# A change to a kernel

A Trainium2 kernel in Tile. Each change is traced through the code before it is run; then its result is given, and at the end why.

## The inputs

From the reference program:

~~~python
kernel_name = 'mk_gnn_preln_d1_gnn_r8_57709c'
_drawn_inputs = setup_inputs
def setup_inputs(seed: int=0):
    np.random.seed(seed)
    _w = jnp.asarray
    def _rec_inputs():
        import jax
        import jax.numpy as jnp
        _gk = jax.random.key(seed)
        x = -0.0003713 + 1 * jax.random.normal(jax.random.fold_in(_gk, 1), (12500, 128), jnp.float32)
        src = jax.random.randint(jax.random.fold_in(_gk, 2), (200000,), 0, 12500, jnp.int32)
        dst = jax.random.randint(jax.random.fold_in(_gk, 3), (200000,), 0, 12500, jnp.int32)
        _o = jnp.argsort(dst, stable=True)
        src = src[_o]
        dst = dst[_o]
        return (x, src, dst)
    x, src, dst = _rec_inputs()
    def _L0_gnn_setup():
        import jax, jax.numpy as jnp
        import numpy as np
        N, E, D, H = (12500, 75000, 128, 512)
        key = jax.random.key(seed)
        ks = jax.random.split(key, 9)
        s = 0.05
        return {'z': jax.random.normal(ks[0], (N, D), dtype=jnp.float32), 'edge_index': jax.random.randint(ks[1], (2, E), 0, N, dtype=jnp.int64), 'Wg': jax.random.normal(ks[2], (D, D), dtype=jnp.float32) * s, 'Ws': jax.random.normal(ks[3], (D, D), dtype=jnp.float32) * s, 'bg': jnp.zeros((D,), dtype=jnp.float32), 'W1': jax.random.normal(ks[4], (D, H), dtype=jnp.float32) * s, 'b1': jnp.zeros((H,), dtype=jnp.float32), 'W2': jax.random.normal(ks[5], (H, H), dtype=jnp.float32) * s, 'b2': jnp.zeros((H,), dtype=jnp.float32), 'W3': jax.random.normal(ks[6], (H, D), dtype=jnp.float32) * s, 'b3': jnp.zeros((D,), dtype=jnp.float32)}
    _L0_gnn_all = _L0_gnn_setup()
    _L0_gnn_in = {k: v for k, v in _L0_gnn_all.items() if k in ('Wg', 'Ws', 'bg', 'W1', 'b1', 'W2', 'b2', 'W3', 'b3')}
    del _L0_gnn_all
    return {'x': x, 'src': src, 'dst': dst, 'L0_gnn_Wg': _L0_gnn_in['Wg'], 'L0_gnn_Ws': _L0_gnn_in['Ws'], 'L0_gnn_bg': _L0_gnn_in['bg'], 'L0_gnn_W1': _L0_gnn_in['W1'], 'L0_gnn_b1': _L0_gnn_in['b1'], 'L0_gnn_W2': _L0_gnn_in['W2'], 'L0_gnn_b2': _L0_gnn_in['b2'], 'L0_gnn_W3': _L0_gnn_in['W3'], 'L0_gnn_b3': _L0_gnn_in['b3']}
def setup_inputs(seed=0):
    import zlib
    import numpy as np
    out = dict(_drawn_inputs(seed))
    spreads = {'L0_gnn_bg': (0.0, 0.1),
     'L0_gnn_b1': (0.0, 0.1),
     'L0_gnn_b2': (0.0, 0.1),
     'L0_gnn_b3': (0.0, 0.1)}
    factors = {}
    for name, (base, spread) in spreads.items():
        noise = np.random.default_rng([zlib.crc32(name.encode()), seed]).standard_normal(out[name].shape)
        drawn = base * np.exp(spread * noise) if base else spread * noise
        out[name] = jnp.asarray(drawn.astype(out[name].dtype))
    for name, factor in factors.items():
        out[name] = (out[name] * factor).astype(out[name].dtype)
    return out
~~~

## The kernel

This version passes the check below.

~~~python
from contextlib import ExitStack
import concourse.bass as bass
import concourse.tile as tile
from concourse import mybir
from concourse._compat import with_exitstack
F32 = mybir.dt.float32
BF16 = mybir.dt.bfloat16
I32 = mybir.dt.int32
U8 = mybir.dt.uint8
AF = mybir.ActivationFunctionType
ALU = mybir.AluOpType
AX = mybir.AxisListType
PSUM = bass.MemoryType.PSUM
P = 128
EPS = 1e-5
CPR = 16
BLK = 512
PIECE = 14
GRP = 8
NRAW = 10
RAW0 = 256
STEP = 40
AHEAD = 48
SLOW0 = 160
EACH = 72
TOGETHER = 4
LOADS = 32
LATE = 12
LEAD = 16
QUICK = 1376
WINDOWS = ((0, 144), (1496, 88), (1536, 56), (1552, 40))
W_RAW = 160
W_MAX = max(W_RAW, *(w for _, w in WINDOWS))
NCOPY = 4
GPIECE = 16
GAHEAD = 3
def windowed(ctx, tc, x, src, dst, Wg, Ws, bg, W1, b1, W2, b2, W3, b3, out, flag):
    nc = tc.nc
    N, D = x.shape
    (E,) = src.shape
    H = W1.shape[1]
    HM = H // P
    NT = -(-N // P)
    NP = NT * P
    ROW = CPR * P
    NROW = -(-E // ROW)
    FULL = E // ROW
    REST = E - FULL * ROW
    NCH = -(-E // P)
    LAST = E - (NCH - 1) * P
    NCOL = NROW * CPR
    RAW1 = RAW0 + NRAW * STEP
    per = N * P // E
    assert D == P and H % P == 0 and per * E == N * P and RAW0 % GRP == STEP % GRP == 0
    assert all(c % GRP == 0 for c, _ in WINDOWS) and RAW1 <= WINDOWS[1][0]
    def raw(c):
        return RAW0 <= c < RAW1 and (c - RAW0) % STEP < GRP
    slow, n = [], 0
    for c in range(SLOW0, NCH - 12):
        if raw(c):
            continue
        if n <= 0:
            slow.append(c)
            n = EACH
        else:
            n -= 1
    def first(w, span=per):
        return (span - w) // 2
    def window(c):
        if raw(c):
            return per * (c - c % GRP) + first(W_RAW, per * GRP), W_RAW
        w = [w for c0, w in WINDOWS if c0 <= c][-1]
        return per * c + first(w), w
    blocks, n = [], 0
    for w in [BLK] * (N // BLK - 1) + [BLK // 2] + [P] * 2 + [P - 16]:
        blocks.append((n, w))
        n += w
    blocks.append((n, N - n))
    assert 0 < N - n <= P
    dram = ctx.enter_context(tc.tile_pool(name="dram", bufs=1, space=bass.MemoryType.DRAM))
    const = ctx.enter_context(tc.tile_pool(name="const", bufs=1))
    raws = ctx.enter_context(tc.tile_pool(name="raws", bufs=1))
    rows_one = ctx.enter_context(tc.tile_pool(name="rows_one", bufs=4))
    rows_in = ctx.enter_context(tc.tile_pool(name="rows_in", bufs=AHEAD))
    ps_c = ctx.enter_context(tc.tile_pool(name="ps_c", bufs=1, space=PSUM))
    ps_a = ctx.enter_context(tc.tile_pool(name="ps_a", bufs=2, space=PSUM))
    ps_m = ctx.enter_context(tc.tile_pool(name="ps_m", bufs=3, space=PSUM))
    ps_b = ctx.enter_context(tc.tile_pool(name="ps_b", bufs=1, space=PSUM))
    ps_t = ctx.enter_context(tc.tile_pool(name="ps_t", bufs=1, space=PSUM))
    rsrc = const.tile([P, NRAW, GRP], I32, name="rsrc")
    rdst = const.tile([P, NRAW, GRP], I32, name="rdst")
    for t, a in ((rsrc, src), (rdst, dst)):
        a = a[RAW0 * P : RAW1 * P].rearrange("(u e) -> u e", u=NRAW)[:, : GRP * P]
        for u0, u1 in ((0, 1), (1, NRAW)):
            nc.sync.dma_start(t[:, u0:u1], a[u0:u1].rearrange("u (p k) -> p u k", p=P))
    jp = const.tile([P, P], I32, name="jp")
    nc.gpsimd.iota(jp, pattern=[[1, P]], base=0, channel_multiplier=-1)
    lane_i = const.tile([P, W_MAX], I32, name="lane_i")
    nc.gpsimd.iota(lane_i, pattern=[[1, W_MAX]], base=0, channel_multiplier=0)
    row_i = const.tile([P, NROW], I32, name="row_i")
    nc.gpsimd.iota(row_i, pattern=[[per * CPR, NROW]], base=0, channel_multiplier=0)
    q_i = const.tile([P, CPR], I32, name="q_i")
    nc.gpsimd.iota(q_i, pattern=[[per, CPR]], base=first(WINDOWS[0][1]), channel_multiplier=0)
    raw_rows = []
    for g in range(NRAW):
        t = raws.tile([P, GRP, D], F32, name=f"raw{g}")
        for j in range(GRP):
            nc.gpsimd.indirect_dma_start(
                out=t[:, j, :], out_offset=None, in_=x,
                in_offset=bass.IndirectOffsetOnAxis(ap=rsrc[:, g, j : j + 1], axis=0),
            )
        raw_rows.append(t)
    ident = const.tile([P, P], F32, name="ident")
    nc.vector.tensor_scalar(ident, jp, 0.0, None, op0=ALU.is_equal)
    ones = const.tile([P, P], BF16, name="ones")
    nc.vector.memset(ones, 1.0)
    eps = const.tile([P, 1], F32, name="eps")
    nc.vector.memset(eps, EPS)
    shared = ps_c.tile([P, BLK], F32, name="shared")
    lane, row_f = shared[:, :W_MAX], shared[:, W_MAX : W_MAX + NROW]
    stats_raw = shared[:, BLK - 2 * NRAW * GRP :].rearrange("p (s c) -> p s c", s=2)
    assert W_MAX + NROW + 2 * NRAW * GRP <= BLK
    nc.vector.tensor_copy(lane, lane_i)
    htab = dram.tile([NP, D], F32, name="htab")
    scol = const.tile([P, NCOL], I32, name="scol")
    dloc = const.tile([P, NCOL], F32, name="dloc")
    def spread(f, k):
        return f[:, :, None].to_broadcast([P, k, D])
    def centre(pool, xt, k, stats, bufs=2):
        nc.vector.tensor_reduce(stats[:, 0], xt, AX.X, ALU.add)
        nc.vector.scalar_tensor_tensor(xt, spread(stats[:, 0], k), -1.0 / D, xt, op0=ALU.mult, op1=ALU.add)
        sq = pool.tile([P, k, D], F32, name=f"sq{k}", bufs=bufs)
        nc.scalar.activation(sq, xt, AF.Square)
        nc.vector.tensor_reduce(stats[:, 1], sq, AX.X, ALU.add)
    def factors(stats):
        nc.scalar.activation(stats[:, 1], stats[:, 1], AF.Sqrt, bias=eps, scale=1.0 / D)
        nc.vector.reciprocal(stats[:, 1], stats[:, 1])
    def scale(h, xt, k, stats):
        nc.vector.scalar_tensor_tensor(h, xt, 0.0, spread(stats[:, 1], k), op0=ALU.max, op1=ALU.mult)
    with tc.tile_pool(name="setup", bufs=1) as sp, tc.tile_pool(name="ln", bufs=2) as ln:
        def indices(name, a, pad, keep):
            r = sp.tile([NROW, ROW], I32, name="idx_raw")
            nc.vector.memset(r, pad)
            even = FULL // 16 * 16
            for s0, s1 in ((0, even), (even, FULL)):
                if s1 > s0:
                    nc.scalar.dma_start(r[s0:s1, :], a[s0 * ROW : s1 * ROW].rearrange("(p e) -> p e", e=ROW))
            nc.scalar.dma_start(r[FULL : FULL + 1, :REST], a[FULL * ROW : E].rearrange("(p e) -> p e", p=1))
            rf = sp.tile([NROW, ROW], F32, name="idx_f")
            nc.vector.tensor_copy(rf, r)
            for q0 in range(0, CPR, 4):
                p = ps_m.tile([P, 4, P], F32, name="pm")
                for q in range(4):
                    nc.tensor.transpose(p[:, q, :NROW], rf[:, (q0 + q) * P : (q0 + q + 1) * P], ident[:NROW, :NROW])
                keep(q0, p[:, :, :NROW].rearrange("p q r -> p r q"))
        def by_row(t):
            return t.rearrange("p (r q) -> p r q", q=CPR)
        def keep_src(q0, p):
            nc.vector.tensor_copy(by_row(scol)[:, :, q0 : q0 + 4], p)
        def keep_dst(q0, p):
            nc.vector.tensor_tensor(
                by_row(dloc)[:, :, q0 : q0 + 4], p, by_row(low)[:, :, q0 : q0 + 4], op=ALU.subtract
            )
        pieces = [(0, 4), (4, PIECE - 4)] + [(t, min(PIECE, NT - t)) for t in range(PIECE, NT, PIECE)]
        for i, (t0, k) in enumerate(pieces):
            xt = ln.tile([P, PIECE, D], F32, name="xt", bufs=3)
            whole = min(N - t0 * P, k * P) // P
            rest = min(N - t0 * P, k * P) - whole * P
            if rest:
                nc.vector.memset(xt[:, whole, :], 0.0)
            nc.sync.dma_start(xt[:, :whole, :], x[t0 * P : (t0 + whole) * P, :].rearrange("(t p) d -> p t d", p=P))
            if rest:
                nc.sync.dma_start(xt[:rest, whole, :], x[(t0 + whole) * P : N, :])
            if i == 1:
                indices("src", src, 0, keep_src)
            stats = ps_a.tile([P, BLK], F32, name="agg")[:, : 2 * k].rearrange("p (s t) -> p s t", s=2)
            xt = xt[:, :k]
            centre(ln, xt, k, stats)
            factors(stats)
            h = ln.tile([P, PIECE, D], F32, name="h")
            scale(h[:, :k], xt, k, stats)
            nc.sync.dma_start(htab[t0 * P : (t0 + k) * P, :].rearrange("(t p) d -> p t d", p=P), h[:, :k])
        low = sp.tile([P, NCOL], F32, name="low")
        nc.vector.tensor_copy(row_f, row_i)
        nc.vector.tensor_tensor(
            by_row(low), row_f[:, :, None].to_broadcast([P, NROW, CPR]), q_i[:, None, :].to_broadcast([P, NROW, CPR]),
            op=ALU.add,
        )
        for c0, w in WINDOWS[1:]:
            v = low[:, c0:]
            nc.vector.tensor_scalar(v, v, float(first(w) - window(c0 - 1)[0] + per * (c0 - 1)), None, op0=ALU.add)
        indices("dst", dst, 2 * N, keep_dst)
        steps, at = (t[:, RAW0:RAW1].rearrange("p (u k) -> p u k", k=STEP) for t in (dloc, low))
        nc.vector.scalar_tensor_tensor(
            steps[:, :, :GRP], rdst, float(first(WINDOWS[0][1]) - first(W_RAW, per * GRP)),
            at[:, :, :1].to_broadcast([P, NRAW, GRP]), op0=ALU.add, op1=ALU.subtract,
        )
    wg = const.tile([P, D], F32, name="wg")
    nc.scalar.dma_start(wg, Wg)
    ws = const.tile([P, D], F32, name="ws")
    nc.scalar.dma_start(ws, Ws)
    w1 = const.tile([P, H], F32, name="w1")
    nc.scalar.dma_start(w1, W1)
    w2 = const.tile([P, HM, H], F32, name="w2")
    nc.scalar.dma_start(w2, W2.rearrange("(k p) f -> p k f", p=P))
    w3 = const.tile([P, HM, D], F32, name="w3")
    nc.scalar.dma_start(w3, W3.rearrange("(k p) f -> p k f", p=P))
    bgc = const.tile([P, 1], F32, name="bgc")
    nc.scalar.dma_start(bgc, bg.rearrange("(p o) -> p o", o=1))
    b1c = const.tile([P, HM], F32, name="b1c")
    b2c = const.tile([P, HM], F32, name="b2c")
    for m in range(HM):
        nc.scalar.dma_start(b1c[:, m : m + 1], b1[m * P : (m + 1) * P].rearrange("(p o) -> p o", o=1))
        nc.scalar.dma_start(b2c[:, m : m + 1], b2[m * P : (m + 1) * P].rearrange("(p o) -> p o", o=1))
    b3c = const.tile([P, 1], F32, name="b3c")
    nc.scalar.dma_start(b3c, b3.rearrange("(p o) -> p o", o=1))
    total = const.tile([1, len(blocks)], F32, name="total")
    ed = ctx.enter_context(tc.tile_pool(name="ed", bufs=3))
    ml = ctx.enter_context(tc.tile_pool(name="ml", bufs=2))
    rows_t, ohs, acc = {}, {}, {}
    class pe:
        def matmul(*a, **k):
            tc.keep_in_program_order(nc.tensor.matmul(*a, **k))
        def transpose(*a, **k):
            tc.keep_in_program_order(nc.tensor.transpose(*a, **k))
    def flat(t):
        return t.rearrange("p a b -> p (a b)")
    def sp_dma(*a):
        tc.keep_in_program_order(nc.sync.dma_start(*a))
    def gather(c):
        r = rows_in.tile([P, D], F32, name="rows")
        nc.gpsimd.indirect_dma_start(
            out=r, out_offset=None, in_=htab,
            in_offset=bass.IndirectOffsetOnAxis(ap=scol[:, c : c + 1], axis=0),
        )
        rows_t[c] = r
    ROWB = 4 * D
    hbytes = htab.rearrange("n d -> (n d)").bitcast(U8)
    at_i = const.tile([len(slow), P], I32, name="at_i")
    for i, c in enumerate(slow):
        nc.scalar.dma_start(at_i[i : i + 1, :], src[c * P : (c + 1) * P].rearrange("(o p) -> o p", o=1))
    place = const.tile([len(slow), P], I32, name="place")
    nc.vector.tensor_scalar(place, at_i, float(ROWB), None, op0=ALU.mult)
    class act:
        def activation(*a, **k):
            tc.keep_in_program_order(nc.scalar.activation(*a, **k))
        def copy(*a):
            tc.keep_in_program_order(nc.scalar.copy(*a))
    def row_loads():
        for i, c in enumerate(slow):
            r = rows_one.tile([P, D], F32, name="srows")
            rows_t[c] = r
            rb = r.bitcast(U8)
            for p0 in range(0, P, LOADS):
                loads, vs = nc.values_load_multi_w_load_instructions(
                    place[i : i + 1, p0 : p0 + LOADS], engines=[mybir.EngineType.SP], min_val=0,
                    max_val=(N - 1) * ROWB,
                    skip_runtime_bounds_check_because="src holds rows of x, as the indirect DMAs take it to",
                )
                for ld in loads:
                    tc.keep_in_program_order(ld)
                for p, v in enumerate(vs, p0):
                    sp_dma(rb[p : p + 1, :], hbytes[bass.ds(v, ROWB)].rearrange("(o b) -> o b", o=1))
                    if (p + 1) % TOGETHER == 0:
                        yield
    def raw_stats(i):
        return stats_raw[:, :, i * GRP : (i + 1) * GRP]
    def raw_scaled(i):
        h = raw_rows[i]
        scale(h, h, GRP, raw_stats(i))
        for j in range(GRP):
            rows_t[RAW0 + i * STEP + j] = h[:, j]
    OHS = 4
    PITCH = WINDOWS[0][1] + per * (GRP - 1)
    oh_bufs = [const.tile([P, GRP, PITCH], F32, name=f"oh{i}") for i in range(OHS)]
    oh_w = [WINDOWS[0][1]] * OHS
    for t in oh_bufs:
        nc.vector.memset(t, 0.0)
    counts = {}
    def onehot(g):
        k = min(GRP, NCH - g * GRP)
        lo, w = window(g * GRP)
        is_raw = raw(g * GRP)
        oh = ed.tile([P, GRP, W_RAW], F32, name="ohr", bufs=2) if is_raw else oh_bufs[g % OHS]
        if not is_raw and w < oh_w[g % OHS]:
            nc.vector.memset(oh[:, :, w : oh_w[g % OHS]], 0.0)
            oh_w[g % OHS] = w
        nc.vector.tensor_tensor(
            oh[:, :k, :w], lane[:, None, :w].to_broadcast([P, k, w]),
            dloc[:, g * GRP : g * GRP + k][:, :, None].to_broadcast([P, k, w]), op=ALU.is_equal,
        )
        ohs[g] = oh
        step, n = (oh.shape[2], w) if is_raw else (PITCH - per, w + per * (k - 1))
        cnt = ed.tile([P, PITCH], BF16, name="cnt", bufs=16)
        part, row, col = oh.ap
        shifted = bass.AP(tensor=oh.tensor, offset=oh.offset, ap=[part, [col[0], n], [step * col[0], k]])
        with nc.allow_low_precision(reason="whole numbers up to the chunks of a group"):
            nc.vector.tensor_reduce(cnt[:, :n], shifted, AX.X, ALU.add)
        counts[g] = (lo, n, cnt)
    reach = [[] for _ in blocks]
    for c in range(NCH):
        lo, w = window(c)
        for b, (n, m) in enumerate(blocks):
            if lo < n + m and lo + w > n:
                reach[b].append(c)
    rds = {}
    def count(b):
        n, m = blocks[b]
        dg = flat(ps_m.tile([P, 4, P], F32, name="pm"))
        groups = sorted({c // GRP for c in reach[b]})
        for g in groups:
            lo, w, cnt = counts[g]
            a0, a1 = max(lo, n), min(lo + w, n + m)
            pe.matmul(
                dg[:, a0 - n : a1 - n], ones, cnt[:, a0 - lo : a1 - lo], start=(g == groups[0]), stop=(g == groups[-1]),
                skip_group_check=True,
            )
        rd = ml.tile([P, BLK], F32, name="rd", bufs=3)
        nc.vector.tensor_scalar(rd[:, :m], dg[:, :m], 1.0, None, op0=ALU.max)
        nc.vector.tensor_reduce(total[:, b : b + 1], dg[:1, :m], AX.X, ALU.add)
        nc.vector.reciprocal(rd[:, :m], rd[:, :m])
        rds[b] = rd
    across = [[c for c in reach[b] if c in reach[b + 1]] for b in range(len(blocks) - 1)] + [[]]
    inside = [[c for c in cs if c not in across[b] and (b == 0 or c not in across[b - 1])] for b, cs in enumerate(reach)]
    assert all(sum(c in cs for cs in across + inside) == 1 for c in range(NCH))
    edge = {}
    def edge_span(b):
        spans = [window(c) for c in across[b]]
        return min(lo for lo, _ in spans), max(lo + w for lo, w in spans)
    def add(c):
        rows, oh = rows_t.pop(c), ohs[c // GRP][:, c % GRP]
        lo, w = window(c)
        b = min(b for b, cs in enumerate(reach) if c in cs)
        n, m = blocks[b]
        if c in across[b]:
            e0, e1 = edge_span(b)
            if c == across[b][0]:
                edge[b] = ps_b.tile([P, BLK], F32, name="edge")
            pe.matmul(
                edge[b][:, lo - e0 : lo - e0 + w], rows, oh[:, :w], start=(c == across[b][0]),
                stop=(c == across[b][-1]), skip_group_check=True,
            )
            if c == across[b][-1]:
                sums = ed.tile([P, BLK], F32, name="sums", bufs=2)
                act.copy(sums[:, : e1 - e0], edge.pop(b)[:, : e1 - e0])
                edges[b] = sums
            return
        a0, a1 = max(lo, n), min(lo + w, n + m)
        if b not in acc:
            acc[b] = ps_a.tile([P, BLK], F32, name="agg")
            start = True
        else:
            start = False
        pe.matmul(
            acc[b][:, a0 - n : a1 - n], rows, oh[:, a0 - lo : a1 - lo], start=start,
            stop=(c == inside[b][-1] and not across[b]), skip_group_check=True,
        )
    edges = {}
    def merge(b):
        e0, e1 = edge_span(b)
        sums = edges.pop(b)
        for i in (b, b + 1):
            n, m = blocks[i]
            a0, a1 = max(e0, n), min(e1, n + m)
            new = i not in acc
            if new:
                acc[i] = ps_a.tile([P, BLK], F32, name="agg")
            pe.matmul(
                acc[i][:, a0 - n : a1 - n], ident, sums[:, a0 - e0 : a1 - e0], start=new, stop=(i == b),
                skip_group_check=True,
            )
    owns, hTs, xss, stores = {}, {}, {}, []
    def own(s):
        n0 = s * BLK
        n = min(BLK, N - n0)
        k = -(-n // P)
        hb = ml.tile([P, BLK // P, D], F32, name="hb", bufs=2)
        sp_dma(hb[:, :k], htab[n0 : n0 + k * P, :].rearrange("(t p) d -> p t d", p=P))
        owns[s] = hb
    def own_turned(s):
        k = -(-min(BLK, N - s * BLK) // P)
        hb = owns.pop(s)
        pt = ps_t.tile([P, BLK // P, P], F32, name="pt")
        for t in range(k):
            pe.transpose(pt[:, t, :], hb[:, t, :], ident)
        hT = ml.tile([P, BLK], F32, name="hT")
        act.copy(hT[:, : k * P], pt[:, :k, :].rearrange("p t n -> p (t n)"))
        hTs[s] = hT
    def own_part(b):
        n0, n = blocks[b]
        whole = n // P
        if n == BLK:
            xb = ml.tile([P, BLK // P, D], F32, name="xb")
        else:
            xb = ml.tile([P, -(-n // P), D], F32, name=f"xs{b}", bufs=1)
        if whole:
            sp_dma(xb[:, :whole, :], x[n0 : n0 + whole * P, :].rearrange("(t p) d -> p t d", p=P))
        if n > whole * P:
            sp_dma(xb[: n - whole * P, whole, :], x[n0 + whole * P : n0 + n, :])
        xss[b] = xb
    h0s, h1s, h2s, h3s = {}, {}, {}, {}
    def costs(b):
        n = blocks[b][1]
        return n, 4 * (n / 2400 + 0.003), 0.5 + n / 1200
    def wide(b):
        return (P, 2) if blocks[b][1] <= P else (BLK, 1)
    def part0(b):
        n, mm, hop = costs(b)
        s, off = divmod(blocks[b][0], BLK)
        if n == BLK:
            own_part(b)
        yield 0, 0
        mT = ml.tile([P, BLK], F32, name="mT")
        nc.vector.tensor_tensor(mT[:, :n], acc[b][:, :n], rds.pop(b)[:, :n], op=ALU.mult)
        yield mm, 0
        p0 = flat(ps_m.tile([P, 4, P], F32, name="pm"))
        pe.matmul(p0[:, :n], ws, hTs[s][:, off : off + n], start=True, stop=False)
        yield mm, n / 90
        pe.matmul(p0[:, :n], wg, mT[:, :n], start=False, stop=True)
        h0s[b] = ml.tile([P, BLK], F32, name="h0")
        act.activation(h0s[b][:, :n], p0[:, :n], AF.Relu, bias=bgc)
    def part1(b, spread):
        n, mm, hop = costs(b)
        size, bufs = wide(b)
        h0, h1s[b] = h0s.pop(b), ml.tile([P, HM, size], F32, name=f"h1_{size}", bufs=bufs)
        for m in range(HM):
            if spread and m > 1:
                yield 0, 0
            yield mm, hop if m == 0 else 0
            p1 = flat(ps_m.tile([P, 4, P], F32, name="pm"))
            pe.matmul(p1[:, :n], w1[:, m * P : (m + 1) * P], h0[:, :n], start=True, stop=True)
            act.activation(h1s[b][:, m, :n], p1[:, :n], AF.Tanh, bias=b1c[:, m : m + 1])
    def part2(b):
        n, mm, hop = costs(b)
        size, bufs = wide(b)
        h1, h2s[b] = h1s.pop(b), ml.tile([P, HM, size], F32, name=f"h2_{size}", bufs=bufs)
        for m in range(HM):
            p2 = flat(ps_m.tile([P, 4, P], F32, name="pm"))
            for kk in range(HM):
                yield mm, hop if m == 0 and kk == HM - 1 else 0
                pe.matmul(
                    p2[:, :n], w2[:, kk, m * P : (m + 1) * P], h1[:, kk, :n], start=(kk == 0), stop=(kk == HM - 1)
                )
            act.activation(h2s[b][:, m, :n], p2[:, :n], AF.Tanh, bias=b2c[:, m : m + 1])
    def part3(b):
        n, mm, hop = costs(b)
        h2 = h2s.pop(b)
        p3 = flat(ps_m.tile([P, 4, P], F32, name="pm"))
        for kk in range(HM):
            yield mm, hop if kk == HM - 1 else 0
            pe.matmul(p3[:, :n], w3[:, kk, :], h2[:, kk, :n], start=(kk == 0), stop=(kk == HM - 1))
        h3s[b] = ml.tile([P, BLK], F32, name="h3", bufs=1)
        act.activation(h3s[b][:, :n], p3[:, :n], AF.Identity, bias=b3c)
    def part4(b):
        n0, (n, mm, hop) = blocks[b][0], costs(b)
        k, whole = -(-n // P), n // P
        rest = n - whole * P
        xb, h3 = xss.pop(b), h3s.pop(b)
        yield k * 0.225, hop
        po = ps_t.tile([P, BLK // P, P], F32, name="pt")
        for t in range(k):
            r = min(P, n - t * P)
            pe.transpose(po[:r, t, :], h3[:, t * P : t * P + r], ident)
        o = ml.tile([P, BLK // P, D], F32, name="o")
        if whole:
            nc.vector.tensor_tensor(o[:, :whole], po[:, :whole], xb[:, :whole], op=ALU.add)
            stores.append((at, out[n0 : n0 + whole * P, :].rearrange("(t p) d -> p t d", p=P), o[:, :whole, :]))
        if rest:
            nc.vector.tensor_tensor(o[:rest, whole], po[:rest, whole], xb[:rest, whole], op=ALU.add)
            stores.append((at, out[n0 + whole * P : n0 + n, :], o[:rest, whole, :]))
    def one_by_one(*parts):
        for part in parts:
            yield from part()
    def layers(b, before):
        part = lambda f, *a: lambda: f(*a)
        last = [] if before is None else [part(part3, before), part(part4, before)]
        if reach[b][-1] + LEAD < QUICK:
            return one_by_one(
                part(part0, b), *last[:1], part(part1, b, True), *last[1:], part(part2, b)
            )
        return one_by_one(
            *last, part(part0, b), part(part1, b, False), part(part2, b), part(part3, b), part(part4, b)
        )
    order = [c for c in range(NCH) if not raw(c) and c not in slow]
    loading = row_loads()
    work, done, nxt, behind = [], 0, 0, 0
    ngrp = -(-NCH // GRP)
    span = BLK // per
    now = at = 0
    def store(upto):
        while stores and stores[0][0] <= upto:
            sp_dma(*stores.pop(0)[1:])
    def soonest():
        two = work[: 2 if len(work) > 1 and work[1][3] < work[0][3] and work[0][4] else 1]
        return min(two, key=lambda w: max(w[2], now), default=None)
    def go_on(w):
        nonlocal now
        if w:
            now = max(now, w[2]) + w[1]
            w[1:4] = *next(w[0], (None, 0)), w[3] + 1
            w[2] += now
            if w[1] is None:
                work.remove(w)
    own(0)
    own(1)
    own_turned(0)
    onehot(0)
    onehot(1)
    counted = 0
    for c in range(NCH):
        g = c // GRP
        at = c
        store(c if c >= QUICK else c - LATE)
        if c % GRP == 0 and g + 2 < ngrp:
            onehot(g + 2)
            if raw((g + 2) * GRP):
                raw_scaled(((g + 2) * GRP - RAW0) // STEP)
            if 2 <= g < 2 + NRAW:
                centre(ed, raw_rows[g - 2], GRP, raw_stats(g - 2), bufs=1)
            if g == 2 + NRAW:
                factors(stats_raw)
        while c % GRP == GRP // 2 and counted < len(blocks) and reach[counted][-1] // GRP <= g + (c >= QUICK):
            count(counted)
            counted += 1
        while nxt < len(order) and nxt < behind + AHEAD:
            gather(order[nxt])
            nxt += 1
        if not raw(c) and c not in slow:
            behind += 1
            batch = behind * P // (EACH * TOGETHER)
            if behind > SLOW0 - 3 * EACH and batch > (behind - 1) * P // (EACH * TOGETHER):
                next(loading, 0)
        if c >= QUICK:
            there = 7.5 + 1.251 * (NRAW * GRP + order.index(c)) if c not in slow else 0
            while soonest() and max(now, soonest()[2]) < there:
                go_on(soonest())
            now = max(now, there) + 0.27
        add(c)
        lead = LEAD if c < QUICK else 2
        if done < len(blocks) and (c - lead if across[done] else c) >= reach[done][-1]:
            if across[done]:
                merge(done)
            quick = reach[done][-1] + LEAD >= QUICK
            before = done - 1 if done and reach[done - 1][-1] + LEAD < QUICK else None
            work.append([layers(done, before), 0, 0, 0, quick and blocks[done][1] <= P])
            done += 1
        if c % span == span - 10 and (c // span + 1) * BLK < N:
            own_turned(c // span + 1)
            if (c // span + 2) * BLK < N:
                own(c // span + 2)
        if c < QUICK:
            if c % 2 == 0:
                go_on(work[0] if work else None)
        if c == QUICK:
            for b, (_, n) in enumerate(blocks):
                if n < BLK:
                    own_part(b)
    while soonest():
        go_on(soonest())
        store(NCH)
    seen = const.tile([1, 1], F32, name="seen")
    nc.vector.tensor_reduce(seen, total, AX.X, ALU.add)
    nc.vector.tensor_scalar(flag, seen, float(E), None, op0=ALU.not_equal)
def general(ctx, tc, x, src, dst, Wg, Ws, bg, W1, b1, W2, b2, W3, b3, out):
    nc = tc.nc
    N, D = x.shape
    (E,) = src.shape
    H = W1.shape[1]
    HM = H // P
    assert D == P and H % P == 0
    NT = -(-N // P)
    NP = NT * P
    TAIL = N - (NT - 1) * P
    NR = NP + P
    ROW = CPR * P
    NROW = -(-E // ROW)
    FULL = E // ROW
    REST = E - FULL * ROW
    NGROUP = -(-E // (NCOPY * P))
    assert NROW <= P and NT <= P and TAIL < P and REST
    dram = ctx.enter_context(tc.tile_pool(name="g_dram", bufs=1, space=bass.MemoryType.DRAM))
    const = ctx.enter_context(tc.tile_pool(name="g_const", bufs=1))
    keep = ctx.enter_context(tc.tile_pool(name="g_keep", bufs=1))
    htab = dram.tile([NP, D], F32, name="htab")
    agg = [dram.tile([NR, D], F32, name=f"agg{j}") for j in range(NCOPY)]
    jp = const.tile([P, P], I32, name="jp")
    nc.gpsimd.iota(jp, pattern=[[1, P]], base=0, channel_multiplier=-1)
    ident = const.tile([P, P], F32, name="ident")
    nc.vector.tensor_scalar(ident, jp, 0.0, None, op0=ALU.is_equal)
    before = const.tile([P, P], F32, name="before")
    nc.vector.tensor_scalar(before, jp, 0.0, None, op0=ALU.is_lt)
    lane_i = const.tile([P, P], I32, name="lane_i")
    nc.gpsimd.iota(lane_i, pattern=[[1, P]], base=0, channel_multiplier=0)
    lane = const.tile([P, P], BF16, name="lane")
    nc.vector.tensor_copy(lane, lane_i)
    spare_i = const.tile([P, 1], I32, name="spare_i")
    nc.gpsimd.iota(spare_i, pattern=[[1, 1]], base=NP, channel_multiplier=1)
    spare = const.tile([P, 1], F32, name="spare")
    nc.vector.tensor_copy(spare, spare_i)
    eps = const.tile([P, 1], F32, name="eps")
    nc.vector.memset(eps, EPS)
    pieces = [(t, min(GPIECE, NT - t)) for t in range(0, NT, GPIECE)]
    xs = []
    for i, (t0, nt) in enumerate(pieces):
        xt = keep.tile([P, nt, D], F32, name=f"x{i}")
        rows = min(N - t0 * P, nt * P)
        whole = rows // P
        if rows < nt * P:
            nc.vector.memset(xt[:, whole, :], 0.0)
        nc.sync.dma_start(xt[:, :whole, :], x[t0 * P : (t0 + whole) * P, :].rearrange("(t p) d -> p t d", p=P))
        if rows < nt * P:
            nc.sync.dma_start(xt[:TAIL, whole, :], x[(t0 + whole) * P : N, :])
        xs.append(xt)
    cols_pool = tc.tile_pool(name="g_cols", bufs=1)
    cols = cols_pool.__enter__()
    setup = tc.tile_pool(name="g_setup", bufs=1)
    sp = setup.__enter__()
    raw = {}
    for name, a, pad in (("src", src, 0), ("dst", dst, N)):
        r = sp.tile([NROW, ROW], I32, name=f"{name}_raw")
        nc.vector.memset(r, pad)
        even = FULL // 16 * 16
        for lo, hi in ((0, even), (even, FULL)):
            if hi > lo:
                nc.scalar.dma_start(r[lo:hi, :], a[lo * ROW : hi * ROW].rearrange("(p e) -> p e", e=ROW))
        nc.scalar.dma_start(r[FULL : FULL + 1, :REST], a[FULL * ROW : E].rearrange("(p e) -> p e", p=1))
        raw[name] = r
    wg = const.tile([P, D], F32, name="wg")
    nc.scalar.dma_start(wg, Wg)
    ws = const.tile([P, D], F32, name="ws")
    nc.scalar.dma_start(ws, Ws)
    w1 = const.tile([P, H], F32, name="w1")
    nc.scalar.dma_start(w1, W1)
    w2 = const.tile([P, HM, H], F32, name="w2")
    nc.scalar.dma_start(w2, W2.rearrange("(k p) f -> p k f", p=P))
    w3 = const.tile([P, HM, D], F32, name="w3")
    nc.scalar.dma_start(w3, W3.rearrange("(k p) f -> p k f", p=P))
    bgc = const.tile([P, 1], F32, name="bgc")
    nc.scalar.dma_start(bgc, bg.rearrange("(p o) -> p o", o=1))
    b1c = const.tile([P, HM], F32, name="b1c")
    b2c = const.tile([P, HM], F32, name="b2c")
    for m in range(HM):
        nc.scalar.dma_start(b1c[:, m : m + 1], b1[m * P : (m + 1) * P].rearrange("(p o) -> p o", o=1))
        nc.scalar.dma_start(b2c[:, m : m + 1], b2[m * P : (m + 1) * P].rearrange("(p o) -> p o", o=1))
    b3r = const.tile([P, D], F32, name="b3r")
    nc.scalar.dma_start(b3r, bass.AP(tensor=b3.tensor, offset=b3.offset, ap=[[0, P], [1, D]]))
    ZC = NR * D // P // 9
    zero = sp.tile([P, ZC], F32, name="zero")
    nc.gpsimd.memset(zero, 0.0)
    for j in range(NCOPY):
        flat = agg[j].rearrange("(p r) d -> p (r d)", p=P)
        nc.sync.dma_start(
            flat.rearrange("p (i c) -> p i c", c=ZC), zero[:, None, :].to_broadcast([P, 9, ZC])
        )
    NCOL = NROW * CPR
    dcol = cols.tile([P, NROW, CPR], F32, name="dcol")
    scol = cols.tile([P, NROW, CPR], I32, name="scol")
    ps_tr = tc.tile_pool(name="g_ps_tr", bufs=2, space=PSUM)
    pst = ps_tr.__enter__()
    for name, col in (("src", scol), ("dst", dcol)):
        rf = sp.tile([NROW, ROW], F32, name=f"{name}_f", tag="rf")
        nc.vector.tensor_copy(rf, raw[name])
        for q0 in range(0, CPR, 4):
            p = pst.tile([P, 4, P], F32, name="tr")
            for q in range(4):
                nc.tensor.transpose(p[:, q, :NROW], rf[:, (q0 + q) * P : (q0 + q + 1) * P], ident[:NROW, :NROW])
            nc.vector.tensor_copy(col[:, :, q0 : q0 + 4], p[:, :, :NROW].rearrange("p q r -> p r q"))
    dcol = dcol.rearrange("p r q -> p (r q)")
    scol = scol.rearrange("p r q -> p (r q)")
    to_spare = cols.tile([P, NCOL], F32, name="to_spare")
    nc.vector.tensor_scalar(to_spare, dcol, -1.0, spare, op0=ALU.mult, op1=ALU.add)
    dint = sp.tile([P, NCOL], I32, name="dint")
    nc.vector.tensor_copy(dint, dcol)
    part = sp.tile([P, NCOL], I32, name="part")
    nc.vector.tensor_scalar(part, dint, P - 1, None, op0=ALU.bitwise_and)
    dlow = cols.tile([P, NCOL], BF16, name="dlow")
    nc.vector.tensor_copy(dlow, part)
    part2 = sp.tile([P, NCOL], I32, name="part2", tag="part")
    nc.vector.tensor_scalar(part2, dint, 7, None, op0=ALU.logical_shift_right)
    dhigh = cols.tile([P, NCOL], BF16, name="dhigh")
    nc.vector.tensor_copy(dhigh, part2)
    hT = []
    with tc.tile_pool(name="g_ln", bufs=2) as ln:
        for i, (t0, nt) in enumerate(pieces):
            st = ln.tile([P, GPIECE, 6], F32, name="st")
            mv = ln.tile([P, GPIECE, 2], F32, name="mv")
            for t in range(nt):
                nc.vector.bn_stats(st[:, t, :], xs[i][:, t, :])
                nc.vector.bn_aggr(mv[:, t, :], st[:, t, :])
            rstd = ln.tile([P, GPIECE], F32, name="rstd")
            shift = ln.tile([P, GPIECE], F32, name="shift")
            nc.scalar.activation(rstd[:, :nt], mv[:, :nt, 1], AF.Sqrt, bias=eps)
            nc.vector.reciprocal(rstd[:, :nt], rstd[:, :nt])
            nc.vector.scalar_tensor_tensor(
                shift[:, :nt], mv[:, :nt, 0], -1.0, rstd[:, :nt], op0=ALU.mult, op1=ALU.mult
            )
            h = ln.tile([P, GPIECE, D], F32, name="h")
            for t in range(nt):
                nc.scalar.activation(
                    h[:, t, :], xs[i][:, t, :], AF.Relu, bias=shift[:, t : t + 1], scale=rstd[:, t : t + 1]
                )
            nc.sync.dma_start(htab[t0 * P : (t0 + nt) * P, :].rearrange("(t p) d -> p t d", p=P), h[:, :nt, :])
            ht = keep.tile([P, nt * P], F32, name=f"hT{i}")
            for a in range(0, nt, 4):
                k = min(4, nt - a)
                p = pst.tile([P, 4, P], F32, name="tr")
                for t in range(k):
                    nc.tensor.transpose(p[:, t, :], h[:, a + t, :], ident)
                nc.vector.tensor_copy(ht[:, a * P : (a + k) * P], p[:, :k, :].rearrange("p t n -> p (t n)"))
            hT.append(ht)
            nc.vector.tensor_tensor(
                xs[i], xs[i], b3r[:, None, :].to_broadcast([P, nt, D]), op=ALU.add
            )
    ps_tr.__exit__(None, None, None)
    setup.__exit__(None, None, None)
    rdeg = keep.tile([P, NT], F32, name="rdeg")
    G = NCOPY
    with (
        tc.tile_pool(name="g_ed", bufs=2) as ed,
        tc.tile_pool(name="g_ed_in", bufs=GAHEAD + 1) as ed_in,
        tc.tile_pool(name="g_ps_b", bufs=2, space=PSUM) as ps_b,
        tc.tile_pool(name="g_ps_s", bufs=2, space=PSUM) as ps_s,
        tc.tile_pool(name="g_ps_d", bufs=1, space=PSUM) as ps_d,
    ):
        deg = ps_d.tile([P, NT], F32, name="deg")
        def gather(g):
            rows = ed_in.tile([P, G, D], F32, name="rows")
            for j in range(G):
                c = g * G + j
                nc.gpsimd.indirect_dma_start(
                    out=rows[:, j, :], out_offset=None, in_=htab,
                    in_offset=bass.IndirectOffsetOnAxis(ap=scol[:, c : c + 1], axis=0),
                )
            return rows
        def add(g, rows):
            cs = slice(g * G, (g + 1) * G)
            across = ps_b.tile([P, G, P], F32, name="across")
            for j in range(G):
                c = g * G + j
                nc.tensor.transpose(across[:, j, :], dcol[:, c : c + 1].to_broadcast([P, P]), ident)
            same = ed.tile([P, G, P], F32, name="same")
            nc.vector.tensor_tensor(
                same, across, dcol[:, cs][:, :, None].to_broadcast([P, G, P]), op=ALU.is_equal
            )
            dup = ed.tile([P, G, P], F32, name="dup")
            nc.vector.tensor_tensor(dup, same, before[:, None, :].to_broadcast([P, G, P]), op=ALU.mult)
            cnt = ed.tile([P, G], F32, name="cnt")
            nc.vector.tensor_reduce(cnt, dup, AX.X, ALU.add)
            off = ed.tile([P, G], F32, name="off")
            nc.vector.scalar_tensor_tensor(off, cnt, 0.0, to_spare[:, cs], op0=ALU.is_gt, op1=ALU.mult)
            idx = ed.tile([P, G], I32, name="idx", bufs=4)
            nc.vector.tensor_tensor(idx, off, dcol[:, cs], op=ALU.add)
            sums = ps_s.tile([P, G, D], F32, name="sums")
            for j in range(G):
                nc.tensor.matmul(sums[:, j, :], same[:, j, :], rows[:, j, :], start=True, stop=True)
            sums_sb = ed.tile([P, G, D], F32, name="sums_sb", bufs=4)
            nc.scalar.copy(sums_sb, sums)
            for j in range(G):
                nc.gpsimd.indirect_dma_start(
                    out=agg[j], out_offset=bass.IndirectOffsetOnAxis(ap=idx[:, j : j + 1], axis=0),
                    in_=sums_sb[:, j, :], in_offset=None, compute_op=ALU.add,
                )
            low = ed.tile([P, G, P], BF16, name="low")
            nc.vector.tensor_tensor(
                low, dlow[:, cs][:, :, None].to_broadcast([P, G, P]),
                lane[:, None, :].to_broadcast([P, G, P]), op=ALU.is_equal,
            )
            high = ed.tile([P, G, NT], BF16, name="high")
            nc.vector.tensor_tensor(
                high, dhigh[:, cs][:, :, None].to_broadcast([P, G, NT]),
                lane[:, None, :NT].to_broadcast([P, G, NT]), op=ALU.is_equal,
            )
            for j in range(G):
                nc.tensor.matmul(
                    deg, low[:, j, :], high[:, j, :],
                    start=(g == 0 and j == 0), stop=(g == NGROUP - 1 and j == G - 1),
                )
        ahead = [gather(g) for g in range(min(GAHEAD, NGROUP))]
        for g in range(NGROUP):
            if g + GAHEAD < NGROUP:
                ahead.append(gather(g + GAHEAD))
            add(g, ahead.pop(0))
        nc.vector.tensor_scalar(rdeg, deg, 1.0, None, op0=ALU.max)
        nc.vector.reciprocal(rdeg, rdeg)
    cols_pool.__exit__(None, None, None)
    with (
        tc.tile_pool(name="g_ml_in", bufs=3) as ml_in,
        tc.tile_pool(name="g_ml", bufs=2) as ml,
        tc.tile_pool(name="g_ps_t", bufs=2, space=PSUM) as ps_t,
        tc.tile_pool(name="g_ps_m", bufs=4, space=PSUM) as ps_m,
        tc.tile_pool(name="g_ps_o", bufs=2, space=PSUM) as ps_o,
    ):
        for t0 in range(0, NT, 4):
            k = min(4, NT - t0)
            n = k * P
            i, a = divmod(t0, GPIECE)
            parts = ml_in.tile([P, NCOPY, 4, D], F32, name="parts")
            for j in range(NCOPY):
                q = nc.sync if j % 2 == 0 else nc.scalar
                q.dma_start(
                    parts[:, j, :k, :], agg[j][t0 * P : (t0 + k) * P, :].rearrange("(t p) d -> p t d", p=P)
                )
            mean = ml.tile([P, 4, D], F32, name="mean")
            nc.vector.tensor_tensor(mean[:, :k], parts[:, 0, :k], parts[:, 1, :k], op=ALU.add)
            other = ml.tile([P, 4, D], F32, name="other")
            nc.vector.tensor_tensor(other[:, :k], parts[:, 2, :k], parts[:, 3, :k], op=ALU.add)
            nc.vector.tensor_tensor(mean[:, :k], mean[:, :k], other[:, :k], op=ALU.add)
            nc.vector.tensor_tensor(
                mean[:, :k], mean[:, :k], rdeg[:, t0 : t0 + k][:, :, None].to_broadcast([P, k, D]), op=ALU.mult
            )
            pt = ps_t.tile([P, 4, P], F32, name="pt")
            for t in range(k):
                nc.tensor.transpose(pt[:, t, :], mean[:, t, :], ident)
            mT = ml.tile([P, 4 * P], F32, name="mT")
            nc.vector.tensor_copy(mT[:, :n], pt[:, :k, :].rearrange("p t n -> p (t n)"))
            p0 = ps_m.tile([P, 4 * P], F32, name="pm")
            nc.tensor.matmul(p0[:, :n], ws, hT[i][:, a * P : a * P + n], start=True, stop=False)
            nc.tensor.matmul(p0[:, :n], wg, mT[:, :n], start=False, stop=True)
            h0 = ml.tile([P, 4 * P], F32, name="h0")
            nc.scalar.activation(h0[:, :n], p0[:, :n], AF.Relu, bias=bgc)
            h1 = ml.tile([P, HM, 4 * P], F32, name="h1")
            for m in range(HM):
                p1 = ps_m.tile([P, 4 * P], F32, name="pm")
                nc.tensor.matmul(p1[:, :n], w1[:, m * P : (m + 1) * P], h0[:, :n], start=True, stop=True)
                nc.scalar.activation(h1[:, m, :n], p1[:, :n], AF.Tanh, bias=b1c[:, m : m + 1])
            h2 = ml.tile([P, HM, 4 * P], F32, name="h2")
            for m in range(HM):
                p2 = ps_m.tile([P, 4 * P], F32, name="pm")
                for kk in range(HM):
                    nc.tensor.matmul(
                        p2[:, :n], w2[:, kk, m * P : (m + 1) * P], h1[:, kk, :n],
                        start=(kk == 0), stop=(kk == HM - 1),
                    )
                nc.scalar.activation(h2[:, m, :n], p2[:, :n], AF.Tanh, bias=b2c[:, m : m + 1])
            po = ps_o.tile([P, 4, D], F32, name="po")
            for t in range(k):
                for kk in range(HM):
                    nc.tensor.matmul(
                        po[:, t, :], h2[:, kk, t * P : (t + 1) * P], w3[:, kk, :],
                        start=(kk == 0), stop=(kk == HM - 1),
                    )
            o = ml.tile([P, 4, D], F32, name="o")
            nc.vector.tensor_tensor(o[:, :k], po[:, :k], xs[i][:, a : a + k, :], op=ALU.add)
            whole = min(k, (N - t0 * P) // P)
            nc.sync.dma_start(
                out[t0 * P : (t0 + whole) * P, :].rearrange("(t p) d -> p t d", p=P), o[:, :whole, :]
            )
            if whole < k:
                nc.sync.dma_start(out[(t0 + whole) * P : N, :], o[:TAIL, whole, :])
@with_exitstack
def gnn_kernel(ctx: ExitStack, tc: tile.TileContext, *args):
    nc = tc.nc
    keep = ctx.enter_context(tc.tile_pool(name="flags", bufs=1))
    flag = keep.tile([1, 1], I32, name="flag")
    with ExitStack() as inner:
        windowed(inner, tc, *args, flag)
    outside = nc.values_load(flag, min_val=0, max_val=P)
    with tc.If(outside > 0):
        with ExitStack() as inner:
            general(inner, tc, *args)
_INS = [
    "x", "src", "dst", "L0_gnn_Wg", "L0_gnn_Ws", "L0_gnn_bg", "L0_gnn_W1", "L0_gnn_b1",
    "L0_gnn_W2", "L0_gnn_b2", "L0_gnn_W3", "L0_gnn_b3",
]
_OUTS = [((12500, 128), "float32")]
def kernel(**inputs):
    import numpy as _np
    import concourse.bacc as _bacc
    import concourse.tile as _tile
    from concourse import mybir as _mybir
    from concourse.bass_utils import run_bass_kernel_spmd as _run
    nc = _bacc.Bacc("TRN2", target_bir_lowering=False, num_devices=1)
    arrays, args = {}, []
    for name in _INS:
        a = _np.ascontiguousarray(inputs[name])
        arrays[f"in_{name}_dram"] = a
        args.append(nc.dram_tensor(f"in_{name}_dram", a.shape, _mybir.dt.from_np(a.dtype), kind="ExternalInput").ap())
    for i, (shape, dtype) in enumerate(_OUTS):
        dt = _mybir.dt.from_np(_np.dtype(dtype))
        args.append(nc.dram_tensor(f"out_{i}_dram", shape, dt, kind="ExternalOutput").ap())
    with _tile.TileContext(nc) as tc:
        gnn_kernel(tc, *args)
    r = _run(nc, [arrays], core_ids=[0])
    got = tuple(r.results[0][f"out_{i}_dram"] for i in range(len(_OUTS)))
    return got[0]
~~~

## The check

Each version is built for the chip and then run in the instruction-level simulator with its race detector on. The run must end, and the outputs must be finite and agree with the reference within bounds. A version can fail by a data race, a semaphore race, a deadlock, NaN or inf, wrong values, a read of memory that it has not written, or a refusal by the build. The simulator fills memory that was never written with NaN and refuses most reads of bytes that still belong to an earlier tile. Tile gives a tile its slot at its first write; tiles of one tag take their slots in the order in which the code first writes them, while other ready work may be reordered; a deadlock over slots is found when the kernel is built.

## Change 1, to the kernel above

~~~diff
--- before.py
+++ after.py
@@ -27,7 +27,7 @@
 LOADS = 32
 LATE = 12
 LEAD = 16
-QUICK = 1376
+QUICK = 1312
 WINDOWS = ((0, 144), (1496, 88), (1536, 56), (1552, 40))
 W_RAW = 160
 W_MAX = max(W_RAW, *(w for _, w in WINDOWS))
@@ -130,7 +130,10 @@
         nc.vector.tensor_reduce(stats[:, 0], xt, AX.X, ALU.add)
         nc.vector.scalar_tensor_tensor(xt, spread(stats[:, 0], k), -1.0 / D, xt, op0=ALU.mult, op1=ALU.add)
         sq = pool.tile([P, k, D], F32, name=f"sq{k}", bufs=bufs)
-        nc.scalar.activation(sq, xt, AF.Square)
+        if bufs > 1:
+            nc.scalar.activation(sq, xt, AF.Square)
+        else:
+            nc.vector.tensor_tensor(sq, xt, xt, op=ALU.mult)
         nc.vector.tensor_reduce(stats[:, 1], sq, AX.X, ALU.add)
     def factors(stats):
         nc.scalar.activation(stats[:, 1], stats[:, 1], AF.Sqrt, bias=eps, scale=1.0 / D)
@@ -398,25 +401,25 @@
         if n > whole * P:
             sp_dma(xb[: n - whole * P, whole, :], x[n0 + whole * P : n0 + n, :])
         xss[b] = xb
-    h0s, h1s, h2s, h3s = {}, {}, {}, {}
+    mTs, h0s, h1s, h2s, h3s = {}, {}, {}, {}, {}
     def costs(b):
         n = blocks[b][1]
         return n, 4 * (n / 2400 + 0.003), 0.5 + n / 1200
     def wide(b):
         return (P, 2) if blocks[b][1] <= P else (BLK, 1)
+    def mean(b):
+        n, mm, hop = costs(b)
+        yield 0, 0
+        mTs[b] = ml.tile([P, BLK], F32, name="mT")
+        nc.vector.tensor_tensor(mTs[b][:, :n], acc[b][:, :n], rds.pop(b)[:, :n], op=ALU.mult)
     def part0(b):
         n, mm, hop = costs(b)
         s, off = divmod(blocks[b][0], BLK)
-        if n == BLK:
-            own_part(b)
-        yield 0, 0
-        mT = ml.tile([P, BLK], F32, name="mT")
-        nc.vector.tensor_tensor(mT[:, :n], acc[b][:, :n], rds.pop(b)[:, :n], op=ALU.mult)
         yield mm, 0
         p0 = flat(ps_m.tile([P, 4, P], F32, name="pm"))
         pe.matmul(p0[:, :n], ws, hTs[s][:, off : off + n], start=True, stop=False)
         yield mm, n / 90
-        pe.matmul(p0[:, :n], wg, mT[:, :n], start=False, stop=True)
+        pe.matmul(p0[:, :n], wg, mTs.pop(b)[:, :n], start=False, stop=True)
         h0s[b] = ml.tile([P, BLK], F32, name="h0")
         act.activation(h0s[b][:, :n], p0[:, :n], AF.Relu, bias=bgc)
     def part1(b, spread):
@@ -433,6 +436,8 @@
     def part2(b):
         n, mm, hop = costs(b)
         size, bufs = wide(b)
+        if n == BLK:
+            own_part(b)
         h1, h2s[b] = h1s.pop(b), ml.tile([P, HM, size], F32, name=f"h2_{size}", bufs=bufs)
         for m in range(HM):
             p2 = flat(ps_m.tile([P, 4, P], F32, name="pm"))
@@ -471,15 +476,17 @@
     def one_by_one(*parts):
         for part in parts:
             yield from part()
-    def layers(b, before):
+    def layers(b, prev, older):
         part = lambda f, *a: lambda: f(*a)
-        last = [] if before is None else [part(part3, before), part(part4, before)]
+        of = lambda block, *parts: [] if block is None else [part(f, block) for f in parts]
         if reach[b][-1] + LEAD < QUICK:
             return one_by_one(
-                part(part0, b), *last[:1], part(part1, b, True), *last[1:], part(part2, b)
+                part(mean, b), *of(older, part3), part(part0, b), *of(prev, part2), *of(older, part4),
+                part(part1, b, True),
             )
         return one_by_one(
-            *last, part(part0, b), part(part1, b, False), part(part2, b), part(part3, b), part(part4, b)
+            *of(older, part3), *of(prev, part2), *of(older, part4), *of(prev, part3, part4),
+            part(mean, b), part(part0, b), part(part1, b, False), *of(b, part2, part3, part4),
         )
     order = [c for c in range(NCH) if not raw(c) and c not in slow]
     loading = row_loads()
@@ -541,10 +548,11 @@
             if across[done]:
                 merge(done)
             quick = reach[done][-1] + LEAD >= QUICK
-            before = done - 1 if done and reach[done - 1][-1] + LEAD < QUICK else None
-            work.append([layers(done, before), 0, 0, 0, quick and blocks[done][1] <= P])
+            prev, older = (i if i >= 0 and reach[i][-1] + LEAD < QUICK else None for i in (done - 1, done - 2))
+            older = None if quick and prev is None else older
+            work.append([layers(done, prev, older), 0, 0, 0, quick and blocks[done][1] <= P])
             done += 1
-        if c % span == span - 10 and (c // span + 1) * BLK < N:
+        if c % span == span // 2 and (c // span + 1) * BLK < N:
             own_turned(c // span + 1)
             if (c // span + 2) * BLK < N:
                 own(c // span + 2)
~~~

### Trace

1. Diff, in order.
   - `QUICK` goes from 1376 to 1312.
   - `centre`: with `bufs=1` (raw groups) the square moves from ScalarE to VectorE, same `sq` tile.
   - `part0` loses the mean, which becomes `mean(b)` with `mTs` (tag `mT`).
   - `own_part(b)` moves to the start of `part2` (tag `xb`, 2 slots).
   - `layers(b, prev, older)` reorders the parts over three blocks (tags `h0`, `h1_512`, `h2_512`, `h3`, `pm`, `pt`).
   - The main loop computes `prev` and `older`.
   - `own_turned` moves from `c % 64 == 54` to `c % 64 == 32` (tag `hT` in `ml`, 2 slots; tag `pt`, 1 slot).

2. Constants: per = 8, NCH = 1563, span = 64. Blocks 0..22 are 512 wide, then 256, 128, 128, 112, 100. `reach[b][-1]` = 64(b+1)+8 for the wide blocks (455 for block 6, through the raw window). `reach + 16 < 1312` holds up to b = 19, so block 20 is the first quick one.

3. `centre` on VectorE: fp32 `sq` and `xt` are both in SBUF, both in full-partition tiles, with one output. It reads `xt` after the in-place write, a tracked dependency. Legal.

4. `layers` for done = 0: `i >= 0` gives None, None. Done = 1: prev 0. Done = 2: prev 1, older 0. Block 20: prev 19, older 18, both finished there. Block 21: prev None because 1352+16 ≥ 1312, and older is forced to None. Each block's part2, part3 and part4 occur once.

5. Single slots: work b runs part3(b-2), which reads h2(b-2), then part2(b-1), which writes h2(b-1). Part2(b-1) reads h1(b-1) before part1(b) writes h1(b). In work 20, part4(18) reads h3(18) before part3(19) writes h3(19). `xb`: b-2 and b-1 live together in two slots. These close.

6. `count`: at c = 1292, 1288//8 = 161 ≤ 161, so `rds[19]` exists before mean(19) at c = 1306. For block 20 the count comes at c = 1348, with `counts[169]` made by the two-ahead `onehot`. Closed.

7. Trip count: slow work b has 1+4+2+16+1+6 = 30 yields, 31 calls, against 32 even chunks per span. It fits.

8. `hT` has two slots. Does hT(b+2) meet a hT(b) still to be read? Work b enters at c = 64(b+1)+24. Calls run at +24, +26, +28, +30, then `own_turned(b+2)` is traced at +32, before that chunk's call. The `ws` matmul reading `hTs[b]` is call 7, at +36, for b ≥ 2. So the copy into hT(b+2), which needs hT(b)'s slot, is traced before hT(b)'s last reader. Both are pinned: `tc.keep_in_program_order` wraps `act.copy` and `pe.matmul`.

9. In the slow phase, is that a cycle? Between the copy and the `ws` matmul, PE holds only part3(b-2)'s last two matmuls, whose h2 was written in work b-1, and adds into acc[b+1]. The p0 tile needs a `pm` slot; only p3 is held by an activation behind the copy, leaving two of three. Nothing PE needs lies behind the copy on ScalarE. The copy waits, PE reaches `ws`, the slot frees. No cycle.

10. Work 20 differs: part3(18), part2(19), part4(18), part3(19), part4(19), mean(20), part0(20). It enters at c = 1354. `own_turned(22)` is traced at c = 1376 (1376//64+1 = 22) and needs the slot of hT(20), since hT(21) is also unread. Which activations are traced before c = 1376?

11. Run the clock. Slow chunks near here are 1335 and 1408, so for 1336..1407 `there` = 7.5 + 1.251(c-16). One matmul costs 4(512/2400+0.003) = 0.865, a hop 0.927, each add 0.27. After c = 1354, `now` = 1681.61.
    - c = 1355: part3(18) matmuls 1, 2. c = 1356: matmul 3, next ready at 1685.40. c = 1357: there 1685.09, none. c = 1358: matmul 4, then part2(19) #1; now 1687.40.
    - c = 1359, 1360: #2, #3; hop. 1361: none. 1362: #4, #5. 1363..1368: one each, to #11. 1369: #12, #13. 1370..1372: #14, #15, #16; now 1704.58, part4(18) ready at 1705.24.
    - c = 1373: there 1705.11, none. 1374: part4(18), part3(19) matmul 1. 1375: matmul 2. 1376: there 1708.86, matmul 3, next behind a hop.
    
    So `own_turned(22)` is traced with part3(19)'s fourth matmul and its `act.activation(h3s[b]...)` still to come, about c = 1378.

12. Orders that follow:
    - the copy into hT(22) waits for hT(20)'s slot, released after `pe.matmul(p0[:, :n], ws, hTs[s]...)` of block 20 (block 20's only reader);
    - that matmul is behind part4(19)'s `pe.transpose(po..., h3...)` in PE program order;
    - those transposes need the h3(19) activation;
    - that activation is behind the copy in ScalarE program order.
    
    This is a closed ring. ScalarE queues are strict FIFO by the Trainium skill's PSUM page, so nothing can overtake once queued; the kept order also stops the scheduler from swapping them.

13. Can the ring open? A third `hT` slot would be needed: `hT = ml.tile([P, BLK], F32, name="hT")` with `ml` bufs=2 gives two. Could hT(20) be released earlier? Block 20 lies wholly in s = 20 and reads it only in part0(20). Moving h3(19) ahead of the copy would need about two more chunks of clock; the arithmetic is fixed by the code, so no schedule choice alters it. Before the change `own_turned(22)` was traced at c = 1398, and block 20 was a slow block whose part0 came first.

14. Remaining: acc[20] is freed by mean(20) on VectorE, not pinned, and depends on earlier PE work, `rds[20]` and `mT`. `xs{b}` tiles are loaded at c = 1312, single-use. No memory fault appears there.

15. Weighing: values, shapes and single-slot tags hold. The slot ring on `hT` at c = 1376 is certain from the traced orders, and it is met while slots are assigned in the build. The margin is two chunks, so the residual doubt is in the clock arithmetic and in what the program-order helper pins. Forecast: deadlock.

Verdict before the run: it deadlocks (chance of passing: 8 in 100).

### Result

The version deadlocked.

~~~text
DeadlockException: Deadlock detected!
Tile hT_16790 (needed by I-16791, InstTensorCopy from kernel.py::251) is waiting for a slot of tag 'hT' (without tag= or offset=, a tile's tag is its name) of pool 'ml' (bufs=2); all of that tag's slots are held by hT_15191, hT_15988.
Tile rows_16824 (needed by I-16827, InstDMACopy from kernel.py::235) is waiting for a slot of tag 'rows' (without tag= or offset=, a tile's tag is its name) of pool 'rows_in' (bufs=48); all of that tag's slots are held by rows_16197, rows_16202, rows_16211, rows_16216, rows_16225, rows_16235, rows_16244, rows_16249, rows_16254, rows_16328, rows_16333, rows_16342, rows_16350, rows_16359, rows_16364, rows_16373, rows_16395, rows_16400, rows_16409, rows_16414, rows_16426, rows_16433, rows_16443, rows_16450, rows_16462, rows_16468, rows_16473, rows_16555, rows_16564, rows_16574, rows_16579, rows_1 [cut]
If the tiles on a line above must be live at the same time, raise bufs= for their tag or give some of them another tag.
  line 889, in kernel: with _tile.TileContext(nc) as tc:
~~~

## Trying a fix

Steps 10 to 12 found it: hT_16790 is the copy into hT(22), and hT_15191 and hT_15988 are hT(20) and hT(21). The cut rows_16824 line follows from the stalled PE. The repair must trace block 20's `ws` matmul before that copy; delaying `own_turned` needs no SBUF.

~~~diff
--- before.py
+++ after.py
@@ -553,5 +553,5 @@
             work.append([layers(done, prev, older), 0, 0, 0, quick and blocks[done][1] <= P])
             done += 1
-        if c % span == span // 2 and (c // span + 1) * BLK < N:
+        if c % span == (span // 2 if c < QUICK else span - 10) and (c // span + 1) * BLK < N:
             own_turned(c // span + 1)
             if (c // span + 2) * BLK < N:
~~~

The copy into hT(22) moves to c = 1398, while block 20's `ws` matmul is traced near 1382, so the wait points backwards. From `QUICK` on the turns fall at 1334, 1398, 1462 and 1526, each once and before its block enters; blocks 21 and 22 read `hT` soon after 1418 and 1482. Slow chunks keep the changed time. No tile grows. The remaining risk is a hidden ring in the reordered parts, or wrong values; neither is visible. Chance of passing: 87 in 100.

The patched version passed the check.

The pass confirms that two `hT` slots suffice once the copy into hT(22) is traced after block 20's `ws` matmul, at 1398; the patched version was not run on a chip. The patch cures the fault and gives up the change's earlier turn for hT(21) to hT(24). That the `rows` line "follows from the stalled PE", and which blocks the tiles belong to, rest on the code's order, as the message names neither. The "must" of the try is too strict: by the code, the ring would also open with the copy traced after part4(19)'s transposes, or with a third `hT` slot.

## Why change 1 failed

A copy that needs a slot must be traced after every reader that frees it, or neither that reader nor anything ahead of it in its pinned queue may wait for something behind the copy or for a slot that the copy must free. `span // 2`, together with the new order in `layers`, which puts part2(19) ahead of part0(20), broke this rule at block 20, the first quick block under `QUICK = 1312`. In the original kernel the copy came at c = 1398, and block 20's part0 opened its work at c = 1368, so the slot's last reader was traced first.

On a chip. The build stops while the instructions are being ordered, so no program exists and nothing reaches a chip.

The trace in hindsight. The forecast was right, and by the right cause; steps 10 to 12 decided it. Steps 13 and 15 understate the margin. Even with h3(19)'s activation ahead of the copy, part4(19)'s transposes would wait for the one `pt` slot, which `own_turned(22)` holds until the copy has run, so the ring stays closed until those transposes are traced first. By step 11's clock that is at c = 1379, three chunks after 1376 and not two. Step 13 also asks for a third `hT` slot, where the patched version passes with two by moving the copy. Step 9 is borne out: the patched version keeps two slots and the turn at `span // 2` below `QUICK`, up to hT(20) at c = 1248, and it builds. The message settles step 15's doubt about the clock and the pinning as far as tag, pool and waiting copy go; that the tiles are those of blocks 20 to 22 stays an inference, which the pass supports.

To carry over. When a tile's first write is moved earlier, or its last reader later, between queues kept in program order, count the live tiles of its tag at that write, at the change of phase as well as in the steady state. If they fill `bufs`, follow the last reader's inputs, and what stands ahead of it in its own queue, to see whether any of it is behind the waiting write or needs a slot that this write must free.
